# A change to a kernel

A Trainium2 kernel in raw Bass. Each change is traced through the code before it is run; then its result is given, and at the end why.

## The inputs

From the reference program:

~~~python
kernel_name = 'mk_macaron_d4_jaxref_r8_2a4abe'
~~~

The reference program's inputs, by name, type and shape:

~~~text
L0_attn_w: float32 [16, 256, 128]
L0_attn_Wq: float32 [128, 128]
L0_attn_Wk: float32 [128, 128]
L0_attn_Wv: float32 [128, 128]
L0_attn_Wr: float32 [128, 128]
L0_attn_u_bias: float32 [16, 8]
L0_attn_v_bias: float32 [16, 8]
L0_ffn_bn_gamma: float32 [128]
L0_ffn_bn_beta: float32 [128]
L0_ffn_w_q: float32 [2048, 128]
L0_ffn_keys_p: float32 [8, 32, 2, 128]
L0_ffn_down: float32 [8192, 128]
L0_ffn_up: float32 [8192, 128]
L1_attn_W_qkv: float32 [384, 128]
L1_attn_W_o: float32 [128, 128]
L1_ffn_wqkv: float32 [2, 128, 1536]
L1_ffn_q_scale: float32 [2, 64]
L1_ffn_k_scale: float32 [2, 64]
L1_ffn_wo: float32 [2, 512, 128]
L1_ffn_ln_g: float32 [2, 128]
L1_ffn_ln_b: float32 [2, 128]
L1_ffn_w1: float32 [2, 128, 682]
L1_ffn_b1: float32 [2, 682]
L1_ffn_w2: float32 [2, 341, 128]
L1_ffn_b2: float32 [2, 128]
L2_attn_W_q: float32 [128, 128]
L2_attn_W_k: float32 [128, 128]
L2_attn_W_v: float32 [128, 128]
L2_attn_b_q: float32 [128]
L2_attn_b_k: float32 [128]
L2_attn_b_v: float32 [128]
L2_ffn_router_w: float32 [128, 64]
L2_ffn_gate_w: float32 [64, 128, 64]
L2_ffn_up_w: float32 [64, 128, 64]
L2_ffn_down_w: float32 [64, 64, 128]
L2_ffn_shared_gate_w: float32 [128, 64]
L2_ffn_shared_up_w: float32 [128, 64]
L2_ffn_shared_down_w: float32 [64, 128]
L3_attn_latent_queries: float32 [1, 64, 16, 8]
L3_attn_W_k: float32 [128, 128]
L3_attn_W_v: float32 [128, 128]
L3_attn_W_g: float32 [1024, 128]
L3_attn_W_p: float32 [128, 128]
L3_ffn_w_gate: int32 [384, 128]
L3_ffn_w_up: int32 [384, 128]
L3_ffn_w_down: int32 [128, 384]
~~~

## The kernel

This version passes the check below. Parts that the changes do not touch are left out, as marked.

~~~python
from contextlib import ExitStack
import numpy as np
import concourse.bass as bass
from concourse import mybir
F32 = mybir.dt.float32
I32 = mybir.dt.int32
U32 = mybir.dt.uint32
ALU = mybir.AluOpType
ACT = mybir.ActivationFunctionType
AX = mybir.AxisListType.X
ds = bass.ds
P = 128
D = 128
NB = 16
L = 256
T = NB * L
AHEAD = 2 * L
# ... lines 18 to 21 left out
class Phase:
# ... lines 23 to 26 left out
    def sb(self, name, shape, dt=F32):
        return self.ctx.enter_context(self.nc.sbuf_tensor(f"{self.tag}_{name}", shape, dt))
    def ps(self, name, shape, dt=F32):
        return self.ctx.enter_context(self.nc.psum_tensor(f"{self.tag}_{name}", shape, dt))
    def sem(self, name):
        s = self.nc.alloc_semaphore(f"{self.tag}_{name}")
        self.sems.append(s)
        return s
# ... lines 35 to 40 left out
def constants():
# ... lines 42 to 94 left out
    whole = np.zeros((4, 32, 2), f)
# ... lines 96 to 98 left out
def load(eng, dst, src, sem):
    return eng.dma_start(dst, src, allow_slow_non_contiguous=True).then_inc(sem, 16)
# ... lines 101 to 105 left out
        loaded = [ph.sem(f"loaded{q}") for q in range(4)]
# ... lines 107 to 110 left out
            def _(sp):
                for q in range(4):
                    load(sp, raw[:, q * QUARTER:(q + 1) * QUARTER, :], rows[:, q * QUARTER:(q + 1) * QUARTER, :], loaded[q])
            @block.tensor
            def _(pe):
                for n in range(NT):
                    if n % QUARTER == 0:
                        pe.wait_ge(loaded[n // QUARTER], 16)
                    o = pe.transpose(turned[:, n // 4, n % 4 * P:(n % 4 + 1) * P], raw[:, n, :], ident[:, :])
                    if n % 4 == 3:
                        o.then_inc(turned_up, 1)
            @block.vector
            def _(dve):
                for n in range(0, NBLK, 2):
                    dve.wait_ge(turned_up, n + 1)
                    dve.tensor_copy(X[:, n * BLK:(n + 1) * BLK], turned[:, n, :])
            @block.scalar
            def _(act):
                for n in range(1, NBLK, 2):
                    act.wait_ge(turned_up, n + 1)
                    act.activation(X[:, n * BLK:(n + 1) * BLK], turned[:, n, :], ACT.Copy)
def leave_stream(nc, X, out, ident):
    with Phase(nc, "leave") as ph:
# ... lines 134 to 138 left out
        with nc.Block() as block:
            @block.tensor
            def _(pe):
                for n in range(NT):
                    o = pe.transpose(turned[:, n // 4, n % 4 * P:(n % 4 + 1) * P], X[:, n * P:(n + 1) * P], ident[:, :])
                    if n % 4 == 3:
                        o.then_inc(turned_up, 1)
            @block.vector
            def _(dve):
                for n in range(0, NBLK, 2):
                    dve.wait_ge(turned_up, n + 1)
                    dve.tensor_copy(rows[:, 4 * n:4 * n + 4, :].rearrange("p n c -> p (n c)"), turned[:, n, :]).then_inc(stored_even, 1)
            @block.scalar
            def _(act):
                for n in range(1, NBLK, 2):
                    act.wait_ge(turned_up, n + 1)
                    act.activation(rows[:, 4 * n:4 * n + 4, :].rearrange("p n c -> p (n c)"), turned[:, n, :],
                                   ACT.Copy).then_inc(stored_odd, 1)
            @block.sync
            def _(sp):
                for q in range(4):
                    sp.wait_ge(stored_even, q + 1)
                    sp.wait_ge(stored_odd, q + 1)
# ... lines 162 to 168 stand in the diff
        means, devs, squares, vars_, logs, invs = (ph.sem(n) for n in ("means", "devs", "squares", "vars", "logs", "invs"))
        at = [slice(s * BLK, (s + 1) * BLK) for s in range(NBLK)]
        if learned:
            hs = ph.sb("hs", [P, T])
            lg, lb = ph.sb("lg", [P, 1]), ph.sb("lb", [P, 1])
# ... lines 174 to 185 stand in the diff
                    for s in range(NBLK):
                        pool.tensor_copy(by_sequence(hs[64:P, at[s]])[:, :, 1:L],
                                         by_sequence(X[64:P, at[s]])[:, :, 0:L - 1]).then_inc(lower, 1)
            @block.tensor
            def _(pe):
                if learned:
                    pe.wait_ge(zeroed, 1)
                for s in range(NBLK + 2):
                    if s < NBLK:
                        if learned:
                            pe.wait_ge(upper, s + 1)
                            pe.wait_ge(lower, s + 1)
                        pe.matmul(stat[:, s, :], ones_mean[:, :], src[:, at[s]], start=True, stop=True).then_inc(means, 1)
                    if s >= 2:
                        pe.wait_ge(squares, s - 1)
                        pe.matmul(stat[:, s - 2, :], ones_mean[:, :], sq[:, s - 2, :], start=True, stop=True).then_inc(vars_, 1)
# ... lines 202 to 243 left out
def full_attention(nc, tag, R, XN, A, W, ident):
    scale = D ** -0.5
    with Phase(nc, tag) as ph:
# ... lines 247 to 249 left out
        S, E = ph.sb("S", [P, 2, L]), ph.sb("E", [P, 2, L])
# ... lines 251 to 253 left out
        wq, wk, wv = (ph.sb(n, [P, D]) for n in ("wq", "wk", "wv"))
        bias = ph.sb("bias", [P, 3])
        PJ, VP = ph.ps("PJ", [P, 512]), ph.ps("VP", [P, 512])
        SC, TU = ph.ps("SC", [P, 2, 512]), ph.ps("TU", [P, 2, 512])
# ... lines 258 to 260 left out
        sm = {n: ph.sem(n) for n in names}
        with nc.Block() as block:
            @block.sync
            def _(sp):
                load(sp, wq[:, :], W["q"], sm["loaded"])
                load(sp, wk[:, :], W["k"], sm["loaded"])
                load(sp, wv[:, :], W["v"], sm["loaded"])
                load(sp, bias[:, :], W["bias"], sm["loaded"])
            @block.gpsimd
            def _(pool):
                pool.memset(zeros[:, :], 0.0).then_inc(sm["cleared"], 1)
# ... lines 272 to 322 left out
                    dve.tensor_copy(xs[:, :], XN[:, seq]).then_inc(sm["staged"], 1)
# ... lines 324 to 338 left out
def strip_attention(nc, tag, kind, R, XN, A, W, ident, shifted=None):
    rel = kind == "rel"
    NH, HD, G, WIN = 16, 8, 8, 384
    NW = 3 if rel else 2
# ... lines 343 to 348 left out
    with Phase(nc, tag) as ph:
        xs = ph.sb("xs", [P, L])
        wq, wk, wv = (ph.sb(n, [P, P]) for n in ("wq", "wk", "wv"))
        spread = ph.sb("spread", [P, 2, 3, G, 2, 8, 8], BF)
        whole, rest1, rest2 = (ph.sb(n, [P, NW, L]) for n in ("whole", "rest1", "rest2"))
        part = ph.sb("part", [P, 2, 3, NW, L], BF)
        strips = ph.sb("strips", [P, G, NW, L + 2], BF)
        S, E = ph.sb("S", [P, 2, 2, 2, L]), ph.sb("E", [P, 2, 2, 2, L])
# ... lines 357 to 362 left out
        TU = ph.ps("TU", [P, NT, 4, P])
        OT = ph.ps("OT", [P, 2, L])
        PJ, EX = ph.ps("PJ", [P, 512]), ph.ps("EX", [P, 512])
# ... lines 366 to 374 left out
        else:
            wqx, wkx, wo = (ph.sb(n, [P, P]) for n in ("wqx", "wkx", "wo"))
# ... lines 377 to 382 left out
        sm = {n: ph.sem(n) for n in names}
        written = [[ph.sem(f"written{i}{t}") for t in range(2)] for i in range(2)] if rel else None
        landed = [[ph.sem(f"landed{i}{t}") for t in range(2)] for i in range(4)] if rel else None
        loads = 16 * (7 if rel else 8)
# ... lines 387 to 401 left out
        with nc.Block() as block:
# ... lines 403 to 443 left out
            def _(pool):
                pool.tensor_copy(xs[:, :], XN[:, 0:L]).then_inc(sm["staged"], 1)
# ... lines 446 to 459 left out
                    pool.tensor_copy(xs[:, :], XN[:, ds(n * L, L)]).then_inc(sm["staged"], 1)
# ... lines 461 to 470 left out
                def split(n, par):
# ... lines 472 to 700 left out
            def _(dve):
                dve.sem_inc(sm["added"], 1)
# ... lines 703 to 772 left out
                    dve.tensor_tensor(R[:, ds(n * L, L)], EX[:, 0:L], R[:, ds(n * L, L)], ALU.add).then_inc(sm["added"], 1)
# ... lines 774 to 798 left out
                    prepare(0)
                    keep_distances()
                else:
# ... lines 802 to 817 stand in the diff
        sq, m1, m2 = (ph.sb(n, [P, 2, NH, HD]) for n in ("sq", "m1", "m2"))
        ssum, clipped, log, inv, near, fine = (ph.sb(n, [P, 2, 2 * NH]) for n in ("ssum", "clipped", "log", "inv", "near", "fine"))
        qk = ph.sb("qk", [P, 2, 2, NH, HD])
        QKT = ph.sb("QKT", [P, 2, 4, L])
        E0, E1 = ph.sb("E0", [P, NH, P]), ph.sb("E1", [P, NH, L])
        nmax, total, rec = (ph.sb(n, [P, 16]) for n in ("nmax", "total", "rec"))
        ETa, ETb = ph.sb("ETa", [P, 4, P]), ph.sb("ETb", [P, 4, P])
# ... lines 825 to 835 stand in the diff
            return isinstance(n, int) and n == 0
        def last_one(n):
            return isinstance(n, int) and n == LAST
# ... lines 839 to 844 left out
        def sequences(engine, body):
            body(0, 0)
            with engine.Fori(0, (NB - 2) // 2) as i:
                for odd in range(2):
# ... lines 849 to 877 stand in the diff
                def rotate(n, t, turned):
                    pool.wait_ge(sm["m_made"], 2 * n + t + 1)
                    if not first(n):
                        pool.wait_ge(sm["turned0"], turned)
                    pool.tensor_tensor(qk[:, t, :, :, :], m1[:, :, :, :], m2[:, :, :, :], ALU.add).then_inc(sm["rotated"], 1)
                def scale(n, t):
# ... lines 884 to 886 left out
                    share = fine[:, t, :].rearrange("p (h o) -> p h o", o=1).broadcast_to([P, 2 * NH, HD])
                    pool.tensor_tensor(one, one, share, ALU.mult).then_inc(sm["qk_ready"], 1)
                def weigh(n, u):
                    pool.wait_ge(sm["recips"], 3 * n + u + 1)
                    heads = slice(0, 8) if u == 0 else slice(4 + 4 * u, 8 + 4 * u)
                    E = E0[:, :, :] if u == 0 else E1[:, 4 * (u - 1):4 * u, 64:L]
# ... lines 893 to 902 stand in the diff
                scale(0, 1)
                rotate(1, 0, 1)
                def sequence(n, par):
                    if not last_one(n):
                        pool.wait_ge(sm["v_made"], n + 1)
# ... lines 908 to 911 left out
                        pool.wait_ge(sm["staged"], 2 * n + 6)
# ... lines 913 to 920 left out
                    weigh(n, 2)
                    if not last_one(n):
                        rotate(n + 2, 0, use(n, 2) + 1)
# ... lines 924 to 932 stand in the diff
                    pe.matmul(PJ[:, 0, :], x, wq[:, :], start=True, stop=True)
                    pe.matmul(PJ[:, 1, :], x, wk[:, :], start=True, stop=True).then_inc(sm["qk_made"], 1)
                def values(n, par):
                    pe.wait_ge(sm["squared"], 2 * n + 3)
                    for t in range(2):
                        last = pe.matmul(PJ[:, t, :], xs[:, par, t * P:(t + 1) * P], wv[:, :], start=True, stop=True)
                    last.then_inc(sm["v_made"], 1)
                def score(n, u):
# ... lines 941 to 944 left out
                    for b in range(2):
                        m = mask0[:, :, :] if u == 0 else mask1[:, :, :]
                        pe.matmul(S[:, b, 0:heads * w], identb[:, :], m, start=True, stop=False, skip_group_check=True)
                    for g in range(heads):
                        for b in range(2):
                            rows = slice(64 * b, 64 * b + 64)
                            last = pe.matmul(S[:, b, g * w:(g + 1) * w], QKT[rows, 0, base + g, t * P:(t + 1) * P],
# ... lines 952 to 954 left out
                def turn(bank, at, blocks):
                    if not (isinstance(at, int) and at == 0):
                        pe.wait_ge(sm[f"copied{bank}"], at)
                    for i, block_ in enumerate(blocks):
                        last = pe.transpose(TU[:, bank, i * P:(i + 1) * P], block_, ident[:, :])
# ... lines 960 to 972 left out
                def output(n, par):
                    pe.wait_ge(sm["kept0"], n + 1)
                    pe.wait_ge(sm["kept1"], n + 1)
                    for g in range(4):
                        last = pe.matmul(OV[:, 1, 0:L], wo[:, g, :], oT[:, par, g, :], start=g == 0, stop=g == 3)
                    last.then_inc(sm["final"], 1)
                def attend(n, par, u, at):
# ... lines 980 to 982 left out
                    if u == 1 and not first(n):
                        pe.wait_ge(sm["added"], n)
                    for k in range(2):
                        pe.wait_ge(sm[f"copied{k}"], at + 1)
                    for g in range(4 if u == 0 else 2):
                        pair = g if u == 0 else 2 * (u - 1) + g
                        for c in range(1 if u == 0 else 2):
                            for k in range(2):
                                ET = (ETa, ETb)[k]
                                last = pe.matmul(OV[64 * k:64 * k + 64, min(u, 1), pair * P:(pair + 1) * P],
                                                 V[:, par, c, 2 * pair + k, :], ET[:, g if u == 0 else 2 * g + c, :],
                                                 start=c == 0, stop=u == 0 or c == 1)
                    last.then_inc(sm["valued"], 1)
                project(0, 0, 0)
                pe.wait_ge(sm["squared"], 1)
                project(0, 0, 1)
                pe.wait_ge(sm["squared"], 2)
                project(1, 1, 0)
# ... lines 1001 to 1006 stand in the diff
                def sequence(n, par):
                    pe.wait_ge(sm["copied0"], used(n))
                    pe.wait_ge(sm["copied1"], used(n))
# ... lines 1010 to 1019 left out
                    if not last_one(n):
                        pe.wait_ge(sm["squared"], 2 * n + 4)
# ... lines 1022 to 1040 left out
            def _(act):
# ... lines 1042 to 1055 left out
                def exponentials(n, u):
# ... lines 1057 to 1059 left out
                    for b in range(2):
                        for g in range(heads):
                            hh = b * heads + g
                            at_h = at + hh
                            out = E0[:, hh, :] if u == 0 else E1[:, 4 * (u - 1) + hh, 64:L]
                            last = act.activation(out, S[:, b, g * w:(g + 1) * w], ACT.Exp, bias=nmax[:, at_h:at_h + 1],
                                                  accum_out=total[:, at_h:at_h + 1])
                    last.then_inc(sm["exped"], 1)
                def copy(bank, at, dst):
                    act.wait_ge(sm[f"turned{bank}"], at + 1)
                    act.activation(dst, TU[:, bank, :].rearrange("p (i c) -> p i c", i=4), ACT.Copy).then_inc(sm[f"copied{bank}"], 1)
                def copy_values(n, par):
                    act.wait_ge(sm["v_made"], n + 1)
# ... lines 1073 to 1084 stand in the diff
                copy(0, 1, half(1, 1))
                invert(1, 0)
                def keep_first(n, par):
# ... lines 1088 to 1109 left out
                        copy_values(n + 1, 1 - par)
                sequences(act, sequence)
                keep_first(LAST, LAST % 2)
# ... lines 1113 to 1119 stand in the diff
                        dve.wait_ge(sm["rotated"], 2 * n + t)
                    src = flat(PJ[:, :, :])
                    def table(d, lo, hi):
                        return tab[:, t, d, :, lo:hi].rearrange("p w (o c) -> p w o c", o=1).broadcast_to([P, 2, NH, hi - lo])
                    dve.tensor_tensor(m1[:, :, :, :], src, table(0, 0, HD), ALU.mult)
                    dve.tensor_tensor(m2[:, :, :, 0:32], src[:, :, :, 32:HD], table(1, 0, 32), ALU.mult)
                    dve.tensor_tensor(m2[:, :, :, 32:HD], src[:, :, :, 0:32], table(1, 32, HD), ALU.mult).then_inc(sm["m_made"], 1)
                def sum_squares(n, t):
                    dve.wait_ge(sm["squared"], 2 * n + t + 1)
                    dve.tensor_reduce(ssum[:, t, :], sq[:, :, :, :].rearrange("p w h c -> p (w h) c"), AX, ALU.add).then_inc(sm["ssummed"], 1)
                    dve.wait_ge(sm["ssummed"], 2 * n + t + 1)
                    if not first(n):
                        dve.wait_ge(sm["refined"], 2 * n + t - 1)
                    dve.tensor_scalar(clipped[:, t, :], ssum[:, t, :], 1e-24, None, ALU.max).then_inc(sm["clipped"], 1)
                def refine(n, t):
                    dve.wait_ge(sm["inverted"], 2 * n + t + 1)
                    dve.tensor_tensor(near[:, t, :], inv[:, t, :], inv[:, t, :], ALU.mult).then_inc(sm["doubled"], 1)
# ... lines 1137 to 1142 left out
                def largest(n, u):
# ... lines 1144 to 1147 left out
                    dst = nmax[:, at:at + 2 * heads].rearrange("p (b g) -> p b g", b=2)
# ... lines 1149 to 1162 left out
                    dve.tensor_tensor(at, OV[:, 1, 0:L], at, ALU.add).then_inc(sm["added"], 1)
# ... lines 1164 to 1202 left out
                    if not last_one(n):
                        copy(use(n, 4), queries(1))
                sequences(dve, sequence)
# ... lines 1206 to 1250 stand in the diff
                    pe.wait_ge(sm["hidden"], NC * s + NC)
                    if s >= U:
                        pe.wait_ge(sm["added"], s - U + 1)
                    for c in range(NC):
                        last = pe.matmul(OUT[:, s % U, :], wd[0:width[c], c, :], hid[0:width[c], s % U, c, :],
                                         start=c == 0, stop=c == NC - 1)
                    last.then_inc(sm["out_made"], 1)
                for k in range(NBLK * NC):
                    s, c = k // NC, k % NC
                    x = XN[:, s * BLK:(s + 1) * BLK]
                    if k >= 2:
                        pe.wait_ge(sm["hidden"], k - 1)
                    cols = slice(c * P, c * P + width[c])
                    pe.matmul(G[0:width[c], k % 2, :], wg[:, cols], x, start=True, stop=True).then_inc(sm["gate_made"], 1)
                    pe.matmul(UP[0:width[c], k % 2, :], wu[:, cols], x, start=True, stop=True).then_inc(sm["up_made"], 1)
                    if c == 1 and s >= 1:
                        down(s - 1)
# ... lines 1268 to 1274 stand in the diff
                    act.wait_ge(sm["gate_made"], k + 1)
                    if k >= 2:
                        act.wait_ge(sm["hidden"], k - 1)
                    if gelu:
                        act.activation(gate_on[0:n, k % 2, :], G[0:n, k % 2, :], ACT.Gelu,
                                       bias=bg[0:n, c:c + 1]).then_inc(sm["gated"], 1)
                    else:
# ... lines 1282 to 1288 stand in the diff
                    dve.tensor_scalar(wd[:, :, :], idn[:, :, :], 1.0 / 127.0, None, ALU.mult).then_inc(sm["weights_ready"], 1)
                def residual(s):
                    dve.wait_ge(sm["out_made"], s + 1)
                    at = slice(s * BLK, (s + 1) * BLK)
                    if gelu:
                        dve.scalar_tensor_tensor(R[:, at], OUT[:, s % U, :], b2[:, 0:1], R[:, at], ALU.add, ALU.add).then_inc(sm["added"], 1)
                        if into is not None:
                            dve.wait_ge(sm["added"], s + 1)
                            dve.scalar_tensor_tensor(into[:, at], R[:, at], 0.5, into[:, at], ALU.mult, ALU.add)
                    else:
                        dve.scalar_tensor_tensor(R[:, at], OUT[:, s % U, :], 0.5, R[:, at], ALU.mult, ALU.add).then_inc(sm["added"], 1)
                for k in range(NBLK * NC):
                    s, c = k // NC, k % NC
                    n = width[c]
                    dve.wait_ge(sm["gated"], k + 1)
                    dve.wait_ge(sm["up_made"], k + 1)
# ... lines 1305 to 1315 left out
def latent_attention(nc, tag, X, XN, A, W, ident):
    scale = 8 ** -0.5
    NP_ = 8
    with Phase(nc, tag) as ph:
        xs, xopen = ph.sb("xs", [P, L]), ph.sb("xopen", [P, 2, 64])
        wk, wkx, wv, wp = (ph.sb(n, [P, P]) for n in ("wk", "wkx", "wv", "wp"))
        wg = ph.sb("wg", [P, 1024])
# ... lines 1323 to 1330 left out
        prT, att = ph.sb("prT", [P, NP_, P]), ph.sb("att", [P, NP_, P])
# ... lines 1332 to 1335 left out
        PJ, PV = ph.ps("PJ", [P, 512]), ph.ps("PV", [P, 512])
# ... lines 1337 to 1340 left out
        sm = {n: ph.sem(n) for n in names}
        loads = 16 * (8 + 16)
# ... lines 1343 to 1347 left out
            def _(sp):
                for dst, n in ((wk, "k"), (wkx, "k_crossed"), (wv, "v"), (wp, "p"), (wg, "g")):
                    load(sp, dst[:, :], W[n], sm["loaded"])
                load(sp, rt[:, :, :], A["rope8"], sm["loaded"])
                load(sp, lmask[:, :], A["latent_mask"], sm["loaded"])
                load(sp, own[:, :, :], A["own_head"], sm["loaded"])
                sp.wait_ge(sm["cleared"], 1)
                for h in range(16):
                    load(sp, lat[8 * h:8 * h + 8, h // 2, (h % 2) * 64:(h % 2) * 64 + 64], W["q"][h, :, :], sm["loaded"])
            @block.gpsimd
            def _(pool):
                pool.memset(lat[:, :, :], 0.0).then_inc(sm["cleared"], 1)
                def rotated_keys(q):
                    pool.wait_ge(sm["parts_made"], q + 1)
                    pool.tensor_tensor(kr[:, :], parts[:, 0, :], parts[:, 1, :], ALU.add).then_inc(sm["k_ready"], 1)
                rotated_keys(0)
                with pool.Fori(0, NB) as b:
                    for t in range(2):
                        pool.wait_ge(sm["ginverted"], 2 * b + t + 1)
                        pool.tensor_tensor(g3[:, t, :, :], g2[:, t, :, :], spread(ginv[:, t, :], 64), ALU.mult).then_inc(sm["gates"], 1)
                    rotated_keys(b + 1)
# ... lines 1369 to 1463 left out
                dve.sem_inc(sm["added"], 1)
# ... lines 1465 to 1468 left out
                    dve.tensor_copy(xs[:, :], XN[:, ds(q * L, L)]).then_inc(sm["staged"], 1)
# ... lines 1470 to 1502 left out
                    dve.tensor_reduce(ssum[:, :], pr[:, :, :], AX, ALU.add).then_inc(sm["ssummed"], 1)
# ... lines 1504 to 1519 left out
                    dve.tensor_tensor(X[:, at], PJ[:, 0:L], X[:, at], ALU.add).then_inc(sm["added"], 1)
def product_key_experts(nc, tag, X, XN, A, W, ident, eps):
    NH, NK, E = 8, 32, 1024
    U = 2
    RING, SG_RING, W_RING = 8, 2, 4
    with Phase(nc, tag) as ph:
        wq = ph.sb("wq", [P, 16, P])
        keys = ph.sb("keys", [P, 2, NH, NK])
        fused = ph.sb("fused", [P, 2, NH, NK])
        down, up = ph.sb("down", [P, E]), ph.sb("up", [P, 8, P])
# ... lines 1530 to 1538 left out
        S, w = ph.sb("S", [P, RING, E]), ph.sb("w", [P, W_RING, E])
# ... lines 1540 to 1544 left out
        OUT, SIM = HT[:, 0, 0:P], HT[:, 1, :]
        names = ("loaded stats moments sds invs scales negs affine fused_made fused_ready normed sim_made sim_copied "
                 "tops cands bests summed sigm weighed w_turned h_made h_on mixed out_made added passed").split()
        sm = {n: ph.sem(n) for n in names}
        loads = 16 * 6
        with nc.Block() as block:
            @block.sync
            def _(sp):
                load(sp, gam[:, :], W["gamma"].rearrange("(p c) -> p c", c=1), sm["loaded"])
                load(sp, bet[:, :], W["beta"].rearrange("(p c) -> p c", c=1), sm["loaded"])
                load(sp, wq[:, :, :], W["w_q"].rearrange("(n k) c -> k n c", k=P), sm["loaded"])
                load(sp, keys[:, :, :, :], W["keys"], sm["loaded"])
                load(sp, down[:, :], W["down"], sm["loaded"])
                load(sp, up[:, :, :], W["up"].rearrange("(n e) c -> e n c", e=P), sm["loaded"])
# ... lines 1559 to 1563 left out
            def _(pool):
                def tile(t, s):
                    pool.wait_ge(sm["sim_copied"], t + 1)
                    for h in range(NH):
                        pool.wait_ge(sm["weighed"], NH * t + h + 1)
                        a = sim[:, s, 0, h, :].rearrange("p (i o) -> p i o", o=1).broadcast_to([P, NK, NK])
                        c = sim[:, s, 1, h, :].rearrange("p (o i) -> p o i", o=1).broadcast_to([P, NK, NK])
                        pool.tensor_tensor(S[:, h, :].rearrange("p (a c) -> p a c", a=NK), a, c, ALU.add).then_inc(sm["summed"], 1)
                tiles(pool, tile)
            @block.tensor
            def _(pe):
# ... lines 1575 to 1582 left out
                def hidden(t):
# ... lines 1584 to 1613 left out
            def _(act):
# ... lines 1615 to 1626 left out
                def gelu(t, slot):
# ... lines 1628 to 1651 left out
                dve.sem_inc(sm["added"], 1)
# ... lines 1653 to 1697 left out
                    dve.scalar_tensor_tensor(X[:, at], OUT, 0.5, X[:, at], ALU.mult, ALU.add).then_inc(sm["added"], 1)
# ... lines 1699 to 1701 left out
NE, CAP = 64, 64
NPAIRS = NE // 2
def routed_experts(nc, tag, X, XN, A, W, ident, rows_dram):
    NPAIR = NE // 2
    BF = mybir.dt.bfloat16
    with ExitStack() as keep:
# ... lines 1708 to 1712 left out
        whole = keep.enter_context(nc.sbuf_tensor(f"{tag}_whole", [P, 2], F32))
# ... lines 1714 to 1729 left out
        before = ph.sb("before", [P, 2, NE])
# ... lines 1731 to 1733 left out
        sm = {n: ph.sem(n) for n in names}
# ... lines 1735 to 1755 left out
            def _(pool):
                pool.memset(none[:, :], 0.0).then_inc(sm["none_set"], 1)
                pool.wait_ge(sm["parts_in"], 16)
                pool.tensor_copy(part[:, :, :], parts[:, :, :]).then_inc(sm["part_set"], 1)
                pool.wait_ge(sm["part_set"], 1)
# ... lines 1761 to 1776 left out
            def _(act):
                with act.Fori(0, NT // U) as g:
                    act.wait_ge(sm["trip_done"], g + 1)
                    act.wait_ge(sm["rows_out"], 16 * U * g + 16)
                    for s in range(U):
                        act.activation(xs[:, s, :], XN[:, ds((U * g + s) * P, P)], ACT.Copy).then_inc(sm["staged"], 1)
                    for s in range(U):
                        act.wait_ge(sm["rows_made"], U * g + s + 1)
                        act.activation(sc[:, s, :], LR[:, s, 0:NE], ACT.Sigmoid).then_inc(sm["scored"], 1)
                    for s in range(U):
                        act.activation(rows[:, s, :], LR[:, s, P:2 * P], ACT.Copy).then_inc(sm["rows_copied"], 1)
# ... lines 1788 to 1849 left out
def find_slots(nc, tag, place, part, whole, info):
    NC, CG = 8, CAP // 8
# ... lines 1852 to 1859 left out
        sm = {n: ph.sem(n) for n in names}
        with nc.Block() as block:
            @block.vector
            def _(dve):
                for g in range(CG):
                    if g >= 2:
                        dve.wait_ge(sm["used"], g - 1)
                    for c in range(NC):
                        dve.tensor_scalar(hot[:, g % 2, c, :, :], place[:, :, :], float(NC * g + c + 1), None,
                                          ALU.is_equal).then_inc(sm["hots"], 1)
                dve.wait_ge(sm["whole_made"], 1)
                dve.tensor_scalar(info[:, :], TOK[:, 0:2 * NPAIR].rearrange("p (n k) -> p n k", k=2)[:, :, 0], float(T), None,
                                  ALU.add)
# ... lines 1873 to 1889 left out
            def _(act):
                for g in range(CG):
                    act.wait_ge(sm["used"], g + 1)
                    act.activation(found[:, :, g * NC:(g + 1) * NC].rearrange("p e c -> p c e"),
                                   IN[:, g % 2, :].rearrange("p (c e) -> p c e", c=NC), ACT.Copy).then_inc(sm["kept"], 1)
# ... lines 1895 to 1907 left out
        sm = {n: ph.sem(n) for n in names}
# ... lines 1909 to 1911 left out
            def _(sp):
                for c in range(NPAIR // CH):
                    w = sm[f"weights{c}"]
                    es = slice(2 * CH * c, 2 * CH * (c + 1))
                    load(sp, wgt[:, es, :], W["gate"][es].rearrange("e h i -> h e i"), w)
                    load(sp, wut[:, es, :], W["up"][es].rearrange("e h i -> h e i"), w)
                    load(sp, wdt[:, CH * c:CH * (c + 1), :], down_w[:, CH * c:CH * (c + 1), :], w)
                    if c == 0:
                        load(sp, own[:, :], A["block64"], sm["own_in"])
            @block.gpsimd
            def _(pool):
                pool.wait_ge(sm["toks"], 1)
                for n in range(NPAIR):
                    pool.indirect_dma_start(out=xg[:, n, :], out_offset=None, in_=rows_dram[:, :],
                                            in_offset=bass.IndirectOffsetOnAxis(ap=tok[:, n:n + 1], axis=0)
                                            ).then_inc(sm[f"gathered{n}"], 16)
# ... lines 1928 to 1998 left out
def combine(nc, tag, X, XN, W, info, Eout):
# ... lines 2000 to 2005 left out
    with Phase(nc, tag) as ph:
        lane = ph.sb("lane", [P, T])
        R = 3
# ... lines 2009 to 2014 left out
        OUT = ph.ps("OUT", [P, NB4, 512])
        names = ("loaded counted g_made u_made gated hids hots used out_made added "
                 "part0 part1 part2 rest1 rest2").split()
        sm = {n: ph.sem(n) for n in names}
        def chunk(ap, c):
            return ap[:, c * CH:(c + 1) * CH, :].rearrange("p n c -> p (n c)")
        with nc.Block() as block:
            @block.sync
            def _(sp):
                for dst, n in ((sgw, "sgate"), (suw, "sup"), (sdw, "sdown")):
                    load(sp, dst[:, :], W[n], sm["loaded"])
            @block.gpsimd
            def _(pool):
                pool.iota(lane[:, :], pattern=[[1, T]], base=0, channel_multiplier=0,
                          allow_small_or_imprecise_dtypes=True).then_inc(sm["counted"], 1)
                for c in range(NCH + 1):
                    if c < NCH:
                        pool.wait_ge(sm["part0"], c + 1)
                        pool.tensor_tensor(chunk(rest[:, 0], c), chunk(Eout, c), chunk(part[:, 0], c), ALU.subtract).then_inc(sm["rest1"], 1)
                    if c >= 1:
                        pool.wait_ge(sm["part1"], c)
                        pool.tensor_tensor(chunk(rest[:, 1], c - 1), chunk(rest[:, 0], c - 1), chunk(part[:, 1], c - 1),
                                           ALU.subtract).then_inc(sm["rest2"], 1)
# ... lines 2038 to 2064 left out
            def _(act):
                def gate(k):
# ... lines 2067 to 2094 left out
                    dve.scalar_tensor_tensor(X[:, at], OUT[:, k % NB4, :], 0.5, X[:, at], ALU.mult, ALU.add).then_inc(sm["added"], 1)
# ... lines 2096 to 2112 left out
def build(nc, a, out):
    C = {n[2:]: v for n, v in a.items() if n.startswith("c_")}
    rows_dram = nc.dram_tensor("token_rows", (T + 1, D + NE), F32).ap()
    shifted_dram = nc.dram_tensor("shifted_rows", (8, 2, P, 768), F32).ap()
    with ExitStack() as ctx:
        def sb(name, shape):
            return ctx.enter_context(nc.sbuf_tensor(name, shape, F32))
        X, XN = sb("X", [P, T]), sb("XN", [P, T + AHEAD])
        ident, ones_mean, eps = sb("ident", [P, P]), sb("ones_mean", [P, P]), sb("eps", [P, 1])
        with Phase(nc, "common") as ph:
            loaded = ph.sem("loaded")
            with nc.Block() as block:
                @block.sync
                def _(sp):
                    load(sp, ident[:, :], C["eye"], loaded)
                    load(sp, ones_mean[:, :], C["ones_mean"], loaded)
                    sp.wait_ge(loaded, 32)
                @block.vector
# ... lines 2131 to 2138 stand in the diff
            norm(tag)
# ... lines 2140 to 2161 stand in the diff
        strip_attention(nc, "l0att", "rel", X, XN, C, pick("L0_attn_", q="Wq", k="Wk", v="Wv", r="Wr", u="u_bias", v_bias="v_bias"),
                        ident, shifted_dram)
        layer0_ffn("l0b")
        layer1_ffn("l1a")
        norm("l1att")
        w = pick("L1_attn_", q="q", k="k", v="v", q_crossed="q_crossed", k_crossed="k_crossed", o="W_o")
        strip_attention(nc, "l1att", "rope", X, XN, C, w, ident)
        layer1_ffn("l1b")
        layer2_ffn("l2a")
        norm("l2att")
        full_attention(nc, "l2att", X, XN, C, pick("L2_attn_", q="W_q", k="W_k", v="W_v", bias="bias"), ident)
        layer2_ffn("l2b")
        layer3_ffn("l3a")
        norm("l3att")
        latent_attention(nc, "l3att", X, XN, C, pick("L3_attn_", k="W_k", k_crossed="k_crossed", v="W_v", p="W_p", g="W_g",
                                                     q="latent_queries"), ident)
        layer3_ffn("l3b")
        leave_stream(nc, X, out, ident)
def laid_out(inputs):
# ... lines 2181 to 2199 left out
    qs, ks = w["L1_ffn_q_scale"], w["L1_ffn_k_scale"]
    both = np.stack([qs, ks], axis=1)
# ... lines 2202 to 2229 left out
~~~

## The check

Each version is built for the chip and then run in the instruction-level simulator with its race detector on. The run must end, and the outputs must be finite and agree with the reference within bounds. A version can fail by a data race, a semaphore race, a deadlock, NaN or inf, wrong values, a read of memory that it has not written, or a refusal by the build. The simulator fills memory that was never written with NaN and refuses most reads of bytes that still belong to an earlier tile.

## Change 1, to the kernel above

~~~diff
--- before.py
+++ after.py
@@ -162,7 +162,7 @@
                     sp.dma_start(out_rows[:, q * QUARTER:(q + 1) * QUARTER, :],
                                  rows[:, q * QUARTER:(q + 1) * QUARTER, :]).then_inc(written, 16)
                 sp.wait_ge(written, 4 * 16)
-def layer_norm(nc, tag, X, XN, ones_mean, eps, learned=None):
+def layer_norm(nc, tag, X, XN, ones_mean, eps, learned=None, ahead=None):
     with Phase(nc, tag) as ph:
         stat = ph.ps("stat", [P, NBLK, BLK])
         dev, sq, log, inv = (ph.sb(n, [P, NBLK, BLK]) for n in ("dev", "sq", "log", "inv"))
@@ -174,12 +174,16 @@
             loaded, zeroed, upper, lower, scaled = (ph.sem(n) for n in ("loaded", "zeroed", "upper", "lower", "scaled"))
         src = hs if learned else X
         by_sequence = (lambda ap: ap.rearrange("p (q l) -> p q l", l=L))
+        fetched = ph.sem("fetched")
         with nc.Block() as block:
-            if learned:
-                @block.sync
-                def _(sp):
+            @block.sync
+            def _(sp):
+                if learned:
                     for dst, w in zip((lg, lb), learned):
                         load(sp, dst[:, :], w.rearrange("(p c) -> p c", c=1), loaded)
+                if ahead is not None:
+                    sp.wait_ge(fetched, ahead(sp, fetched))
+            if learned:
                 @block.gpsimd
                 def _(pool):
                     pool.memset(by_sequence(hs[64:P, :])[:, :, 0:1], 0.0).then_inc(zeroed, 1)
@@ -802,16 +806,26 @@
                     rotate(0, 0)
                     rotate(0, 1)
                 steps(dve, step)
-def window_attention(nc, tag, R, A, W, ident):
+def banded_weights(nc, keep, tag, A, W):
+    VW, HD = 512, 64
+    shapes = dict(wq=[P, VW], wk=[P, VW], wv=[P, VW], wo=[P, 4, D], tab=[P, 2, 2, 2, HD], qs=[P, 2, 2, HD], band=[P, 2, L])
+    got = {n: keep.enter_context(nc.sbuf_tensor(f"{tag}_{n}", shape, F32)) for n, shape in shapes.items()}
+    def fetch(sp, sem):
+        load(sp, got["wq"][:, :], W["q"], sem)
+        load(sp, got["wk"][:, :], W["k"], sem)
+        load(sp, got["wv"][:, :], W["v"], sem)
+        load(sp, got["wo"][:, :, :], W["o"], sem)
+        load(sp, got["tab"][:, :, :, :, :], A["xpos_rows"], sem)
+        load(sp, got["qs"][:, :, :, :], W["qk_scale_rows"], sem)
+        load(sp, got["band"][:, :, :], A["band"], sem)
+        return 16 * 7
+    return got, fetch
+def window_attention(nc, tag, R, got, ident):
     NH, HD, VW = 8, 64, 512
     BF = mybir.dt.bfloat16
     with Phase(nc, tag) as ph:
         xs = ph.sb("xs", [P, 2, L])
-        wq, wk, wv = (ph.sb(n, [P, VW]) for n in ("wq", "wk", "wv"))
-        wo = ph.sb("wo", [P, 4, D])
-        tab = ph.sb("tab", [P, 2, 2, 2, HD])
-        qs = ph.sb("qs", [P, 2, 2, HD])
-        band = ph.sb("band", [P, 2, L])
+        wq, wk, wv, wo, tab, qs, band = (got[n] for n in ("wq", "wk", "wv", "wo", "tab", "qs", "band"))
         identb = ph.sb("identb", [P, P], BF)
         mask0, mask1 = ph.sb("mask0", [P, 4, P], BF), ph.sb("mask1", [P, 2, 192], BF)
         back = ph.sb("back", [P, 1])
@@ -825,11 +839,10 @@
         V = ph.sb("V", [P, 2, 2, NH, HD])
         oT = ph.sb("oT", [P, 2, 4, L])
         PJ, S, TU, OV = (ph.ps(n, [P, 2, 512]) for n in ("PJ", "S", "TU", "OV"))
-        names = ("loaded cleared tables back_set staged qk_made v_made squared m_made ssummed clipped logged inverted "
+        names = ("cleared tables back_set staged qk_made v_made squared m_made ssummed clipped logged inverted "
                  "doubled halved refined rotated qk_ready v_copied scored maxed exped turned0 turned1 copied0 "
                  "copied1 valued recips weighed kept0 kept1 final added").split()
         sm = {n: ph.sem(n) for n in names}
-        loads = 16 * 7
         LAST = NB - 1
         flat = (lambda ap: ap.rearrange("p w (h c) -> p w h c", c=HD))
         def first(n):
@@ -849,29 +862,12 @@
                     body(2 * i + 1 + odd, 1 - odd)
             body(LAST, LAST % 2)
         with nc.Block() as block:
-            @block.sync
-            def _(sp):
-                load(sp, wq[:, :], W["q"], sm["loaded"])
-                load(sp, wk[:, :], W["k"], sm["loaded"])
-                load(sp, wv[:, :], W["v"], sm["loaded"])
-                load(sp, wo[:, :, :], W["o"], sm["loaded"])
-                load(sp, tab[:, :, :, :, :], A["xpos_rows"], sm["loaded"])
-                load(sp, qs[:, :, :, :], W["qk_scale_rows"], sm["loaded"])
-                load(sp, band[:, :, :], A["band"], sm["loaded"])
             @block.gpsimd
             def _(pool):
                 pool.memset(xs[:, :, :], 0.0).then_inc(sm["cleared"], 1)
-                pool.memset(E1[:, :, :], 0.0).then_inc(sm["cleared"], 1)
                 pool.memset(back[:, :], 10.0 * float(np.log(2.0))).then_inc(sm["back_set"], 1)
-                pool.tensor_copy(identb[:, :], ident[:, :]).then_inc(sm["tables"], 1)
-                pool.wait_ge(sm["loaded"], loads)
-                pool.wait_ge(sm["cleared"], 2)
-                for g in range(4):
-                    pool.tensor_copy(mask0[:, g, :], band[:, 0, 0:P]).then_inc(sm["tables"], 1)
-                for g in range(2):
-                    pool.tensor_copy(mask1[:, g, :], band[:, 1, 64:L]).then_inc(sm["tables"], 1)
-                for t in range(2):
-                    pool.tensor_tensor(tab[:, t, :, :, :], tab[:, t, :, :, :], qs[:, :, :, :], ALU.mult).then_inc(sm["tables"], 1)
+                pool.wait_ge(sm["cleared"], 1)
+                pool.wait_ge(sm["back_set"], 1)
                 def stage(n, par):
                     pool.tensor_copy(xs[0:64, par, :], R[0:64, ds(n * L, L)]).then_inc(sm["staged"], 1)
                     pool.tensor_copy(xs[64:P, par, 1:L], R[64:P, ds(n * L, L - 1)]).then_inc(sm["staged"], 1)
@@ -893,10 +889,19 @@
                     n_heads, w = (8, P) if u == 0 else (4, 192)
                     share = rec[:, heads].rearrange("p (h o) -> p h o", o=1).broadcast_to([P, n_heads, w])
                     pool.tensor_tensor(E, E, share, ALU.mult).then_inc(sm["weighed"], 1)
-                pool.wait_ge(sm["tables"], 9)
                 stage(0, 0)
                 stage(1, 1)
                 pool.wait_ge(sm["staged"], 4)
+                for t in range(2):
+                    pool.tensor_tensor(tab[:, t, :, :, :], tab[:, t, :, :, :], qs[:, :, :, :], ALU.mult).then_inc(sm["tables"], 1)
+                pool.tensor_copy(identb[:, :], ident[:, :]).then_inc(sm["tables"], 1)
+                for g in range(4):
+                    pool.tensor_copy(mask0[:, g, :], band[:, 0, 0:P]).then_inc(sm["tables"], 1)
+                for g in range(2):
+                    pool.tensor_copy(mask1[:, g, :], band[:, 1, 64:L]).then_inc(sm["tables"], 1)
+                pool.memset(E1[:, :, :], 0.0).then_inc(sm["cleared"], 1)
+                pool.wait_ge(sm["tables"], 9)
+                pool.wait_ge(sm["cleared"], 2)
                 rotate(0, 0, 0)
                 scale(0, 0)
                 rotate(0, 1, 0)
@@ -924,9 +929,6 @@
                 sequences(pool, sequence)
             @block.tensor
             def _(pe):
-                pe.wait_ge(sm["loaded"], loads)
-                pe.wait_ge(sm["tables"], 9)
-                pe.wait_ge(sm["cleared"], 2)
                 def project(n, par, t):
                     x = xs[:, par, t * P:(t + 1) * P]
                     pe.wait_ge(sm["staged"], 2 * n + 2)
@@ -1001,6 +1003,7 @@
                 turn_qk(0, 0, 0)
                 pe.wait_ge(sm["copied0"], 1)
                 pe.wait_ge(sm["copied1"], 1)
+                pe.wait_ge(sm["tables"], 9)
                 score(0, 0)
                 values(0, 0)
                 turn_qk(0, 1, 1)
@@ -1073,12 +1076,12 @@
                     act.activation(V[:, par, :, :, 0:HD], flat(PJ[:, :, :]), ACT.Copy).then_inc(sm["v_copied"], 1)
                 def half(w, t):
                     return QKT[:, w, :, t * P:(t + 1) * P]
-                act.wait_ge(sm["cleared"], 2)
                 square(0, 0)
                 invert(0, 0)
                 square(0, 1)
                 invert(0, 1)
                 copy(0, 0, half(1, 0))
+                act.wait_ge(sm["cleared"], 2)
                 exponentials(0, 0)
                 square(1, 0)
                 copy_values(0, 0)
@@ -1113,7 +1116,7 @@
                 copy(0, use(LAST, 4), ETa[:, :, :])
             @block.vector
             def _(dve):
-                dve.wait_ge(sm["tables"], 9)
+                dve.wait_ge(sm["tables"], 2)
                 def multiply(n, t):
                     dve.wait_ge(sm["qk_made"], 2 * n + t + 1)
                     if not (first(n) and t == 0):
@@ -1206,45 +1209,53 @@
                 copy(use(LAST, 4), ETb[:, :, :])
                 keep_second(LAST, LAST % 2)
                 residual(LAST)
-def gated_ffn(nc, tag, kind, R, XN, W, into=None):
+def ffn_weights(nc, keep, tag, kind, W):
+    HID, NC = (341, 3) if kind == "gelu" else (384, 3)
+    last = HID - 2 * P
+    shapes = dict(wg=[P, HID], wu=[P, HID], wd=[P, NC, D])
+    whole = dict(ba=[P, NC], bg=[P, NC], b2=[P, 1]) if kind == "gelu" else dict(ig=[P, HID], iu=[P, HID], idn=[P, NC, D])
+    got = {n: keep.enter_context(nc.sbuf_tensor(f"{tag}_{n}", shape, F32)) for n, shape in shapes.items()}
+    got.update({n: keep.enter_context(nc.sbuf_tensor(f"{tag}_{n}", shape, F32 if kind == "gelu" else I32)) for n, shape in whole.items()})
+    def fetch_gelu(sp, sem):
+        load(sp, got["wu"][:, :], W["w1"][:, 0:HID], sem)
+        load(sp, got["wg"][:, :], W["w1"][:, HID:2 * HID], sem)
+        load(sp, got["wd"][:, 0:2, :], W["w2"][0:2 * P, :].rearrange("(c p) d -> p c d", p=P), sem)
+        load(sp, got["wd"][0:last, 2, :], W["w2"][2 * P:HID, :], sem)
+        for n, o in (("ba", 0), ("bg", HID)):
+            load(sp, got[n][:, 0:2], W["b1"][o:o + 2 * P].rearrange("(c p) -> p c", p=P), sem)
+            load(sp, got[n][0:last, 2:3], W["b1"][o + 2 * P:o + HID].rearrange("(p c) -> p c", c=1), sem)
+        load(sp, got["b2"][:, :], W["b2"].rearrange("(p c) -> p c", c=1), sem)
+        return 16 * 9
+    def fetch_int8(sp, sem):
+        load(sp, got["ig"][:, :], W["gate"], sem)
+        load(sp, got["iu"][:, :], W["up"], sem)
+        load(sp, got["idn"][:, :, :], W["down"].rearrange("(c p) d -> p c d", p=P), sem)
+        return 16 * 3
+    return got, fetch_gelu if kind == "gelu" else fetch_int8
+def gated_ffn(nc, tag, kind, R, XN, got, into=None, ahead=None):
     gelu = kind == "gelu"
     HID = 341 if gelu else 384
     NC = 3
     width = [min(P, HID - c * P) for c in range(NC)]
     U = 2
     with Phase(nc, tag) as ph:
-        wg, wu = ph.sb("wg", [P, HID]), ph.sb("wu", [P, HID])
-        wd = ph.sb("wd", [P, NC, D])
+        wg, wu, wd = (got[n] for n in ("wg", "wu", "wd"))
         gate_on, hid = ph.sb("gate_on", [P, 2, BLK]), ph.sb("hid", [P, U, NC, BLK])
         G, UP = ph.ps("G", [P, 2, BLK]), ph.ps("UP", [P, 2, BLK])
         OUT = ph.ps("OUT", [P, U, BLK])
-        names = "loaded weights_ready gate_made up_made gated hidden out_made added".split()
+        names = "fetched weights_ready gate_made up_made gated hidden out_made added".split()
         sm = {n: ph.sem(n) for n in names}
         if gelu:
-            ba, bg, b2 = ph.sb("ba", [P, NC]), ph.sb("bg", [P, NC]), ph.sb("b2", [P, 1])
-            loads = 16 * 9
+            ba, bg, b2 = (got[n] for n in ("ba", "bg", "b2"))
         else:
-            ig, iu, idn = ph.sb("ig", [P, HID], I32), ph.sb("iu", [P, HID], I32), ph.sb("idn", [P, NC, D], I32)
-            loads = 16 * 3
+            ig, iu, idn = (got[n] for n in ("ig", "iu", "idn"))
         with nc.Block() as block:
             @block.sync
             def _(sp):
-                if gelu:
-                    load(sp, wu[:, :], W["w1"][:, 0:HID], sm["loaded"])
-                    load(sp, wg[:, :], W["w1"][:, HID:2 * HID], sm["loaded"])
-                    load(sp, wd[:, 0:2, :], W["w2"][0:2 * P, :].rearrange("(c p) d -> p c d", p=P), sm["loaded"])
-                    load(sp, wd[0:width[2], 2, :], W["w2"][2 * P:HID, :], sm["loaded"])
-                    for dst, o in ((ba, 0), (bg, HID)):
-                        load(sp, dst[:, 0:2], W["b1"][o:o + 2 * P].rearrange("(c p) -> p c", p=P), sm["loaded"])
-                        load(sp, dst[0:width[2], 2:3], W["b1"][o + 2 * P:o + HID].rearrange("(p c) -> p c", c=1), sm["loaded"])
-                    load(sp, b2[:, :], W["b2"].rearrange("(p c) -> p c", c=1), sm["loaded"])
-                else:
-                    load(sp, ig[:, :], W["gate"], sm["loaded"])
-                    load(sp, iu[:, :], W["up"], sm["loaded"])
-                    load(sp, idn[:, :, :], W["down"].rearrange("(c p) d -> p c d", p=P), sm["loaded"])
+                if ahead is not None:
+                    sp.wait_ge(sm["fetched"], ahead(sp, sm["fetched"]))
             @block.tensor
             def _(pe):
-                pe.wait_ge(sm["loaded"], loads)
                 if not gelu:
                     pe.wait_ge(sm["weights_ready"], 3)
                 def down(s):
@@ -1268,7 +1279,6 @@
                 down(NBLK - 1)
             @block.scalar
             def _(act):
-                act.wait_ge(sm["loaded"], loads)
                 for k in range(NBLK * NC):
                     c = k % NC
                     n = width[c]
@@ -1282,7 +1292,6 @@
                         act.activation(gate_on[0:n, k % 2, :], G[0:n, k % 2, :], ACT.Silu).then_inc(sm["gated"], 1)
             @block.vector
             def _(dve):
-                dve.wait_ge(sm["loaded"], loads)
                 if not gelu:
                     for dst, src in ((wg, ig), (wu, iu)):
                         dve.tensor_scalar(dst[:, :], src[:, :], 1.0 / 127.0, None, ALU.mult).then_inc(sm["weights_ready"], 1)
@@ -2131,8 +2140,8 @@
                 def _(dve):
                     dve.memset(eps[:, :], LN_EPS)
                     dve.memset(XN[:, T:], 0.0)
-        def norm(tag):
-            layer_norm(nc, tag + "_norm", X, XN, ones_mean, eps)
+        def norm(tag, ahead=None):
+            layer_norm(nc, tag + "_norm", X, XN, ones_mean, eps, ahead=ahead)
         def pick(prefix, **names):
             return {k: a[prefix + v] for k, v in names.items()}
         def layer0_ffn(tag):
@@ -2140,22 +2149,31 @@
             product_key_experts(nc, tag, X, XN, C, pick("L0_ffn_", gamma="bn_gamma", beta="bn_beta", w_q="w_q",
                                                         keys="keys_p", down="down", up="up"), ident, eps)
         def layer1_ffn(tag):
-            norm(tag)
+            w = []
             for n in range(2):
-                w = {k: a["L1_ffn_" + k][n] for k in ("q", "k", "v", "qk_scale_rows", "w1", "b1", "w2", "b2", "ln_g", "ln_b")}
-                w["o"] = a["L1_ffn_wo"][n].rearrange("(g p) d -> p g d", p=P)
-                window_attention(nc, f"{tag}_att{n}", XN, C, w, ident)
-                with nc.sbuf_tensor(f"{tag}_HX{n}", [P, T], F32) as HX:
-                    layer_norm(nc, f"{tag}_ln{n}", XN, HX, ones_mean, eps, (w["ln_g"], w["ln_b"]))
-                    gated_ffn(nc, f"{tag}_ff{n}", "gelu", XN, HX, w, X if n == 1 else None)
+                w.append({k: a["L1_ffn_" + k][n] for k in ("q", "k", "v", "qk_scale_rows", "w1", "b1", "w2", "b2", "ln_g", "ln_b")})
+                w[n]["o"] = a["L1_ffn_wo"][n].rearrange("(g p) d -> p g d", p=P)
+            with ExitStack() as keep:
+                att, fetch_att = banded_weights(nc, keep, f"{tag}_att0", C, w[0])
+                norm(tag, fetch_att)
+                for n in range(2):
+                    window_attention(nc, f"{tag}_att{n}", XN, att, ident)
+                    ff, fetch_ff = ffn_weights(nc, keep, f"{tag}_ff{n}", "gelu", w[n])
+                    following, fetch_att = banded_weights(nc, keep, f"{tag}_att1", C, w[1]) if n == 0 else (None, None)
+                    with nc.sbuf_tensor(f"{tag}_HX{n}", [P, T], F32) as HX:
+                        layer_norm(nc, f"{tag}_ln{n}", XN, HX, ones_mean, eps, (w[n]["ln_g"], w[n]["ln_b"]), fetch_ff)
+                        gated_ffn(nc, f"{tag}_ff{n}", "gelu", XN, HX, ff, X if n == 1 else None, fetch_att)
+                    att = following
         def layer2_ffn(tag):
             norm(tag)
             routed_experts(nc, tag, X, XN, C, pick("L2_ffn_", router="router_w", gate="gate_w", up="up_w", down="down_w",
                                                    sgate="shared_gate_w", sup="shared_up_w", sdown="shared_down_w"),
                            ident, rows_dram)
         def layer3_ffn(tag):
-            norm(tag)
-            gated_ffn(nc, tag, "int8", X, XN, pick("L3_ffn_", gate="w_gate", up="w_up", down="w_down"))
+            with ExitStack() as keep:
+                got, fetch = ffn_weights(nc, keep, tag, "int8", pick("L3_ffn_", gate="w_gate", up="w_up", down="w_down"))
+                norm(tag, fetch)
+                gated_ffn(nc, tag, "int8", X, XN, got)
         enter_stream(nc, a["L0_attn_w"], X, ident)
         layer0_ffn("l0a")
         norm("l0att")
~~~

### Trace

1. Hunks in order.
   - `layer_norm` gains `ahead`, a semaphore `fetched`, and an unconditional sync body.
   - `banded_weights` is new. It allocates wq, wk, wv, wo, tab, qs and band on an outer stack and returns `fetch`.
   - `window_attention` takes `got` and drops `loaded`, its sync body and the waits on it.
   - The Pool set-up is reordered: back and staging first, then tab, identb, masks and E1.
   - PE gets a `tables` 9 wait before `score(0, 0)`. ACT's `cleared` 2 wait moves down. DVE waits for `tables` 2.
   - `ffn_weights` is new. `gated_ffn` takes `got` and `ahead`, and its `loaded` waits go.
   - `layer1_ffn`, `layer3_ffn` and `norm` are rewired.

2. Does every fetch run once, before its reader, into the right buffers? In `layer1_ffn`, `banded_weights(..., att0, C, w[0])` precedes `norm(tag, fetch_att)`, and `w[n]["o"]` is set before either.
   - Trip n=0: attention reads att0. ff0 and att1 are allocated. `layer_norm(..., fetch_ff)` loads ff0, and `gated_ffn(..., fetch_att)` loads att1, since `fetch_att` was rebound.
   - Trip n=1: `att = following` is att1. ff1 is allocated and loaded in its layer_norm. `fetch_att` is None, so nothing is loaded ahead.
   - Each `got` is a local of its own call, so the closures do not share it.
   - Layer 3 loads in `norm(tag, fetch)` and reads in `gated_ffn`.

   Every buffer has one fill before its use.

3. Do the fills complete? `sp.wait_ge(fetched, ahead(sp, fetched))` issues the loads and then waits for the returned count. Banded: seven loads, 112. Gelu: wu, wg, two pieces of wd, two each of ba and bg, b2, so nine loads, 144. Int8: three, 48. The Trainium skill's DMA page says only the full total means that all data has landed, and each wait is for the full total on its own semaphore, separate from `loaded` in the learned norm. The next phase reads without a wait, so the block's end must order the engines. Printed code relies on that: `dve.memset(eps[:, :], LN_EPS)` has no increment and eps is used by later phases, and `enter_stream` copies X without one. SP cannot reach the end of its block before the data is in.

4. Can a prefetch overwrite live bytes? ff0 and att1 are allocated after `window_attention` has left its Phase, and HX comes after them, so lifetimes nest. The addresses may be those of the finished attention, whose block has ended. In `gated_ffn` n=0 the att1 buffers are distinct from HX, ff0, X and XN, all still allocated.

5. Space. Banded: 3*2048 + 2048 + 2048 + 1024 + 2048 = 13312 bytes per partition. Gelu: 1364*2 + 1536 + 28 = 4292. Two of each come to 35208. The learned norm at n=1 adds X 16384, XN 18432, about 1 KiB of constants, HX 16384, and dev, sq, log, inv, hs at 16384 each, 81920. The sum is about 169 KB, far under 208 KiB. Banks are unchanged.

6. Partial buffers: is an unwritten part read? `last = HID - 2 * P` is 85, and `width[2]` is min(128, 85) = 85. wd, ba and bg in chunk 2 are read only at `0:width[c]`. For int8 all of ig, iu and idn are loaded; wg, wu and wd are written by DVE, and PE keeps `weights_ready` 3. The int8 inputs are I32 as before. The tuple `got, fetch_gelu if ... else fetch_int8` groups as intended.

7. Pool start: xs memset gives cleared=1, back memset gives back_set=1, and both are waited for. Then stage(0,0) and stage(1,1) make staged 4. Column 0 of `xs[64:P, par, ...]` keeps the zero, as the copy writes `1:L`. PE dropped `cleared` 2 but waits `staged` 2*n+2 in `project`: 2 for n=0, 4 for n=1. Pool issued those copies after waiting for the memset, so PE inherits it. The GPSIMD page warns that consecutive Pool instructions are no barrier between cores; the explicit waits cover the memset-copy pair.

8. Does ACT read `back` too early? Lines 1042 to 1055 are left out. Even without a wait there, `invert(0, 0)` uses the clipped sums from DVE, which follow `squared`, then `qk_made`, then `staged`, and Pool waited back_set before staging. The path is ordered.

9. DVE now waits `tables` 2. The first two increments are the two `tab * qs` products for t=0 and t=1; identb is the third, masks four to nine (2+1+4+2 = 9). All increments are Pool's, in one queue, listed by the skill as strict FIFO; completion is for all eight cores per instruction. Partial counts of one Pool stream are also what `staged` uses. `table(...)` reads only tab, so two suffices. The in-place scaling happens once per loaded buffer, since att0 and att1 are separate and l1b fetches afresh.

10. identb and the masks: their reader is `pe.matmul(S[:, b, 0:heads * w], identb..., m, ...)` in `score`. The first is `score(0, 0)`, directly behind `pe.wait_ge(sm["tables"], 9)`. The earlier `turn_qk(0, 0, 0)` needs qk from Pool's `scale`, and TensorE transposes use ident, which is older.

11. E1: memset, cleared=2, now late. ACT's first E writer is `exponentials(0, 0)`, behind `act.wait_ge(sm["cleared"], 2)`. Earlier ACT work (square, invert, copy into `half(1, 0)`) touches sq, inv and QKT, not E1. Pool's `weigh` and later PE turns of E1 come after Pool's own `cleared` 2 wait and the `weighed` chain. Columns 0:64 stay zero, as ACT writes `64:L`.

12. Could the new order close a cycle? Up to `tables` 9 and `cleared` 2 Pool waits only on its own increments. PE can project(0,0,0) with staged 2, DVE multiplies with tables 2, Pool then rotates. ACT's `square` no longer waits for cleared. project(1,1,0) needs staged 4, already given. No wait points back to Pool's set-up.

13. Names: `l1a_att1_wq` and `l1a_ff0_wg` occur once each; the phases of those tags no longer create these names. The sync body without `ahead` and without learned is empty, which the printed lines do not make illegal.

14. Weighing: no fault found. The riskiest new access is PE's and DVE's reading of weights with no wait in their own block; `sp.wait_ge(fetched, ahead(sp, fetched))` together with the block end closes it. Next is E1's late memset, closed by ACT's moved `cleared` 2 wait. The left-out lines leave a small remainder. The forecast is that the version will pass.

Verdict before the run: it passes the check (chance of passing: 90 in 100).

### Result

The version passed the check.

## Why change 1 passed

A near version failed with a data race:

~~~text
RaceCondition: Serialization hazard (Pool instruction with Q7 core 4 writing SBUF partitions 64-79 then Pool instruction with Q7 core 0 writing SBUF partitions 64-79): the earlier instruction is Pool instruction #649 and engine Pool is only synchronized with Pool instructions through #648 when the current instruction issues; two Q7 cores both reading, or both writing, the same 16 SBUF partitions at the same time can corrupt data and hang the Pool engine (seen on trn2 hardware). Make the Pool engine wait for the earlier instruction's completion before it issues the current one.
Earlier instruction:
[cut]
~~~

From that version to this one:

~~~diff
--- before.py
+++ after.py
@@ -868,4 +868,5 @@
                 pool.memset(back[:, :], 10.0 * float(np.log(2.0))).then_inc(sm["back_set"], 1)
                 pool.wait_ge(sm["cleared"], 1)
+                pool.wait_ge(sm["back_set"], 1)
                 def stage(n, par):
                     pool.tensor_copy(xs[0:64, par, :], R[0:64, ds(n * L, L)]).then_inc(sm["staged"], 1)
~~~

It could most easily have broken in the Pool set-up. `pool.memset(back[:, :], ...)` covers all 128 partitions, so core 4 writes 64-79. The second copy of `stage`, into `xs[64:P, par, 1:L]`, starts at partition 64. Cores count from that start, so its core 0 writes 64-79. The buffers differ, yet two cores would be writing the same 16 partitions. `pool.wait_ge(sm["back_set"], 1)` prevents this: the memset completes before either copy issues.

The near version differs only by lacking that line. Its message names core 4 then core 0 on 64-79 and Pool synchronized only through #648. Likely #648 is the xs memset, waited on through `cleared`, and #649 the `back` memset; the message is cut before naming them.

Before the change, `pool.wait_ge(sm["tables"], 9)` stood after the `back` memset and before `stage(0, 0)`; later Pool work it counted covered the memset. The change moved that wait behind staging. After staging, `pool.wait_ge(sm["staged"], 4)` guards the return to full-height operations.

The deciding rule, about two cores both writing the same partitions, comes from the message. The GPSIMD page states the related stale-read case and that consecutive Pool instructions are no barrier. No chip run is shown.

The trace in hindsight. Step 7 came nearest: it recorded that `cleared` and `back_set` are both waited for before staging and cited the no-barrier warning. But it applied that warning to the memset-copy pair on xs and never counted cores from partition 64. Step 8 then treated `back_set` only as protection for ACT's read of `back`, and step 14 ranked other accesses as riskiest. The write-write hazard was closed in fact, not in argument. Recounted, the sums 13312, 4292 and 35208, the totals 112, 144 and 48, and the nine `tables` increments hold. Steps 8, 11 and 12 rested partly on left-out lines. The pass settles in the simulator the block-end ordering of step 3 and the empty sync body of step 13; on a chip, not run.

To carry over. When a change moves Pool instructions or removes a wait between them, map cores from each operand's start partition. A full-height write followed by one starting at partition 64 needs a completion wait or an explicit drain between them, even when the buffers differ.
